# A change to a kernel

A Trainium2 kernel in raw Bass. Each change is traced through the code before it is run; then its result is given, and at the end why.

## The inputs

The reference program's inputs, by name, type and shape:

~~~text
x: float32 [64, 32, 512]
ctx_1024: float32 [64, 257, 512]
L0_xattn_ln_gamma: float32 [512]
L0_xattn_ln_beta: float32 [512]
L0_xattn_w_q: float32 [512, 1024]
L0_xattn_w_kv: float32 [512, 2048]
L0_xattn_w_out: float32 [1024, 512]
L0_xattn_b_out: float32 [512]
L0_xattn_gate: float32 [1]
L0_attn_W_Q: float32 [512, 512]
L0_attn_W_K: float32 [512, 512]
L0_attn_W_V: float32 [512, 512]
L0_ffn_w_gate: int32 [1536, 512]
L0_ffn_w_up: int32 [1536, 512]
L0_ffn_w_down: int32 [512, 1536]
~~~

## The kernel

This version passes the check below. Parts that the changes do not touch are left out, as marked.

~~~python
from contextlib import ExitStack
from dataclasses import dataclass
import concourse.bass as bass
from concourse import mybir
ALU = mybir.AluOpType
ACT = mybir.ActivationFunctionType
F32 = mybir.dt.float32
F32R = mybir.dt.float32r
AX_X = mybir.AxisListType.X
P = 128
EPS = 1e-5
class Count:
    def __init__(self, sem, per, credit=0):
        self.sem, self.per, self.credit = sem, per, credit
    def at(self, turn, n):
        first = turn if isinstance(turn, int) else turn.min_val
        assert first * self.per + self.credit + n > 0
        return turn * self.per + (self.credit + n)
class Chain:
    def __init__(self, eng, sem, turn, per, before=0):
        self.eng, self.sem, self.turn, self.per, self.n = eng, sem, turn, per, before
# ... lines 22 to 25 left out
class Scope:
    def __init__(self, nc, ctx, name):
        self.nc, self.ctx, self.name = nc, ctx, name
    def sb(self, name, shape, dt=F32):
        return self.ctx.enter_context(self.nc.sbuf_tensor(f"{self.name}_{name}", shape, dt, align_bytes=64))
    def pair(self, name, shape):
        return self.sb(name + "_hi", shape, F32R), self.sb(name + "_lo", shape, F32R)
    def psum(self):
        return self.ctx.enter_context(self.nc.psum_tensor(f"{self.name}_ps", [P, 8, 512], F32))
    def sem(self, name):
        return self.ctx.enter_context(self.nc.semaphore(f"{self.name}_{name}"))
    def count(self, name, per, credit=0):
        return Count(self.sem(name), per, credit)
def f32(ap):
    return ap.bitcast(F32)
# ... lines 41 to 44 left out
class WeightSplit:
    RING = 6
    def __init__(self, s, pieces, width, dt=F32, scale=1.0):
        self.pieces, self.scale = pieces, scale
# ... lines 49 to 56 left out
    def round(self, act, numbers):
        for n in numbers:
            act.wait_ge(self.loaded[n % self.RING], 16 * (n // self.RING + 1))
            act.activation(self.pieces[n][1], self.raw[n % self.RING][:, :], ACT.Copy, scale=self.scale)\
                .then_inc(self.hi_done, 1)
    def split(self, dve, numbers):
        for n in numbers:
            dve.wait_ge(self.loaded[n % self.RING], 16 * (n // self.RING + 1))
            dve.wait_ge(self.hi_done, n + 1)
            dve.scalar_tensor_tensor(self.pieces[n][2], self.raw[n % self.RING][:, :], self.scale,
# ... lines 67 to 72 left out
    chain.step(ins)
    dve.memset(shifted[:, 0:tiles], EPS)
    for i in range(tiles):
        ins = dve.bn_aggr(moments[:, i, :], stats[:, i, :])
    chain.step(ins)
    dve.tensor_tensor(shifted[:, 0:tiles], shifted[:, 0:tiles], moments[:, 0:tiles, 1], ALU.add)\
        .then_inc(asked.sem, 1)
def norm_scale(dve, dst, src, moments, rstd, tiles):
    for i in range(tiles):
# ... lines 82 to 88 stand in the diff
    N = TT * P
    TURNS = tokens // N
    with ExitStack() as ctx:
        s = Scope(nc, ctx, "q")
        w = s.pair("wq", [P, DC * inner])
        wsrc = wq.rearrange("(c p) n -> c p n", p=P)
        pieces = []
        for h in range(inner // dim):
            for c in range(DC):
                a = c * inner + h * dim
                pieces.append((wsrc[c, :, h * dim:(h + 1) * dim], w[0][:, a:a + dim], w[1][:, a:a + dim]))
        weights = WeightSplit(s, pieces, dim)
        wt = [t[:, :].rearrange("p (c n) -> p c n", c=DC) for t in w]
        xin, xn, xn2 = s.sb("xin", [P, TT, dim]), s.sb("xn", [P, TT, dim]), s.sb("xn2", [P, TT, dim])
        stats, moments = s.sb("stats", [P, TT, 6]), s.sb("moments", [P, TT, 2])
        shifted, rstd, power = s.sb("shifted", [P, TT]), s.sb("rstd", [P, TT]), s.sb("power", [P, TT])
        ident = s.sb("ident", [P, P])
        g, b = s.sb("gamma", [P, DC]), s.sb("beta", [P, DC])
        affine = s.sb("affine", [P, DC, N])
        xT = [s.pair(f"xT{i}", [P, DC, N]) for i in range(2)]
# ... lines 109 to 116 stand in the diff
        var_ready, rstd_done, power_set = s.count("var_ready", 2), s.count("rstd_done", 2), s.sem("power_set")
        turned, affine_done = s.count("turned", DC), s.count("affine_done", DC, 0)
        xhi_done, xlo_done = s.count("xhi_done", DC), s.count("xlo_done", DC)
        q_ready, q_done = s.count("q_ready", PAIRS), s.count("q_done", PAIRS)
        block = ctx.enter_context(nc.Block())
        @block.sync
        def _(sp):
            def load(tokens_of):
                sp.dma_start(xin[:, :, :], x[tokens_of, :].rearrange("(i p) d -> p i d", p=P))\
                    .then_inc(x_loaded.sem, 16)
            for i in range(TT):
                sp.dma_start(xin[:, i, :], x[i * P:(i + 1) * P, :]).then_inc(x_first[i], 16)
            sp.sem_inc(x_loaded.sem, 16)
            sp.dma_start(ident[:, :], identity).then_inc(once, 16)
            sp.dma_start(g[:, :], gamma).then_inc(once, 16)
            sp.dma_start(b[:, :], beta).then_inc(once, 16)
# ... lines 133 to 135 left out
            sp.dma_start(ahead.wk[:, :, :], ahead.wk_src).then_inc(early, 16)
            sp.dma_start(ahead.w_v[:, :, :], ahead.wv_src).then_inc(early, 16)
            sp.dma_start(ahead.raw_T[:, :, :], ahead.T_src).then_inc(early, 16)
            sp.dma_start(ahead.raw_n[:, :, :], ahead.n_src).then_inc(early, 16)
# ... lines 140 to 142 left out
            for done in q_stored:
                sp.wait_ge(done.sem, done.at(0, 16))
            sp.dma_start(ahead.q[:, :, :], q_dram[:, :, 0:P]).then_inc(early, 16)
# ... lines 146 to 164 left out
        def _(dve):
            def normalise(t, chain):
                if t > 0:
                    dve.wait_ge(x_loaded.sem, x_loaded.at(t, 16))
# ... lines 169 to 175 left out
            def split_x(t):
                if t == 0:
                    dve.wait_ge(once, 48)
# ... lines 179 to 190 left out
        def _(act):
            for done in q_stored:
                act.sem_inc(done.sem, 16)
            weights.round(act, range(len(pieces)))
            def high_x(t):
                for c in range(DC):
                    act.wait_ge(affine_done.sem, affine_done.at(t, c + 1))
                    act.activation(xT[t % 2][0][:, c, :], affine[:, c, :], ACT.Copy).then_inc(xhi_done.sem, 1)
            high_x(0)
            for t in range(TURNS):
                def store(m):
                    act.wait_ge(q_done.sem, q_done.at(t, 2 * m + 2))
                    act.dma_start(q_dram[:, 2 * m:2 * m + 2, t * N:t * N + N], q[:, 2 * m:2 * m + 2, :])\
                        .then_inc(q_stored[m].sem, 16)
                for j in range(PAIRS):
                    act.wait_ge(q_ready.sem, q_ready.at(t, j + 1))
                    if j % 2 == 0:
                        act.wait_ge(q_stored[j // 2].sem, q_stored[j // 2].at(t, 0))
                    act.activation(q[:, j, :], ps[:, 4 + j % 4, :], ACT.Copy, scale=scale).then_inc(q_done.sem, 1)
                    if j % 2 == 0 and j > 0:
                        store(j // 2 - 1)
# ... lines 212 to 219 stand in the diff
                pe.wait_ge(normed.sem, normed.at(t, 1))
                for c in range(DC):
                    if t > 0:
                        pe.wait_ge(affine_done.sem, affine_done.at(t - 1, c + 1))
                    for i in range(TT):
                        mm = pe.transpose(ps[:, c, i * P:(i + 1) * P], xn2[:, i, c * P:(c + 1) * P], ident[:, :])
                    mm.then_inc(turned.sem, 1)
            pe.wait_ge(once, 48)
            turn_x(0)
            for t in range(TURNS):
                for j in range(PAIRS):
                    if t > 0 or j >= 4:
                        pe.wait_ge(q_done.sem, q_done.at(t, j - 3))
                    if j == 5 and t + 1 < TURNS:
                        turn_x(t + 1)
                    for c in range(DC):
                        if t == 0 and j % 4 == 0:
                            pe.wait_ge(weights.lo_done, j + c + 1)
                        if j == 0:
                            pe.wait_ge(xlo_done.sem, xlo_done.at(t, c + 1))
# ... lines 240 to 246 stand in the diff
    tokens = q_dram.shape[2]
# ... lines 248 to 253 stand in the diff
    TILES = heads // HT
    BLOCKS = KT * P // SQ
    HE = inner // heads
    assert SK == KT * P + 1 and TILES == 4 and DC == 4 and KT == 2 and 2 * HE == P
    s = Scope(nc, ctx, "x")
    wk, w_v, q, raw_n, raw_T = ahead.wk, ahead.w_v, ahead.q, ahead.raw_n, ahead.raw_T
    fold = hw.fold
    mix = s.sb("mix", [P, DC, GB, heads * SQ])
    cn = [s.pair(f"cn{i}", [P, KT, dim]) for i in range(2)]
    cT = hw.cT
    prob = s.sb("prob", [P, TILES, SKE])
    pT = [s.pair(f"pT{i}", [P, KT, heads * SQ]) for i in range(2)]
    last_p = s.sb("last_p", [P, TILES, GB, SQ])
    last_v = s.sb("last_v", [P, inner])
    last_z, last_t = s.sb("last_z", [P, TILES, SQ]), s.sb("last_t", [P, TILES, SQ])
    own = s.sb("own", [P, GB])
    o = s.pair("o", [P, PAIRS // 2, P])
    blocks = s.sb("blocks", [P, BLOCKS, TILES, SQ])
    prob_T = s.sb("prob_T", [P, KT, heads * SQ])
    negmax, total, share = s.sb("negmax", [P, TILES]), s.sb("total", [P, TILES]), s.sb("share", [P, TILES])
    S_BANK, M_BANK = (0, 1, 2, 5), (6, 7)
    O_BANK = (6, 7)
# ... lines 276 to 281 stand in the diff
    nhi_done, Thi_done = s.count("nhi_done", GB), s.count("Thi_done", GB)
    nlo_done, Tlo_done = s.count("nlo_done", GB), s.count("Tlo_done", GB)
    fold_ready = s.count("fold_ready", PAIRS)
    fold_hi, fold_lo = s.count("fold_hi", 2 * PAIRS), s.count("fold_lo", 2 * PAIRS)
    scores_ready = s.count("scores_ready", GB * TILES)
    max_done, exp_done = s.count("max_done", GB * TILES), s.count("exp_done", GB * TILES)
    share_done, probs_ready = s.count("share_done", GB * TILES), s.count("probs_ready", GB * TILES)
    last_ready, last_turned = s.count("last_ready", GB), s.count("last_turned", 1)
    turned = s.count("turned", GB * TILES)
    moved = s.count("moved", 16 * HT * GB)
# ... lines 292 to 297 left out
    l_loaded, v_ready, v_copied, v_stored = s.sem("l_loaded"), s.sem("v_ready"), s.sem("v_copied"), s.sem("v_stored")
    all_last, lT = mix[0:B, 0, 0:2, :], mix[:, 1, 0, 0:DC * B].rearrange("p (c b) -> p c b", c=DC)
    slots = [wk[:, j, :] for j in range(PAIRS)]
    slots += [a[:, :, :].rearrange("p j n -> p (j n)")[:, h * dim:(h + 1) * dim] for a in (q, raw_T) for h in range(2)]
    RING, PIECES = len(slots), len(hw.pieces)
    w_loaded = [s.sem(f"w_loaded{i}") for i in range(RING)]
    w_hi_done, w_lo_done = s.sem("w_hi_done"), [s.sem("w_lo_pool"), s.sem("w_lo_dve")]
    def w_low(eng, numbers):
        for n in numbers:
            eng.wait_ge(w_hi_done, n + 1)
            eng.tensor_tensor(hw.pieces[n][2], slots[n % RING], f32(hw.pieces[n][1]), ALU.subtract)\
                .then_inc(w_lo_done[n % 2], 1)
# ... lines 310 to 315 stand in the diff
        def load_T(t, b):
            sp.dma_start(raw_T[:, :, :], ctx_T[t * GB + b].rearrange("(c p) k -> p c k", p=P)).then_inc(T_loaded.sem, 16)
        def load_n(t, b):
            sp.dma_start(raw_n[:, :, :], ahead.by_blocks(ctx_nat[t * GB + b, 0:KT * P, :]))\
                .then_inc(n_loaded.sem, 16)
        def exchange(t, b):
            sp.wait_ge(turned.sem, turned.at(t, (b + 1) * TILES))
            for g in range(HT):
                sp.dma_start(prob_T[:, :, g * P:(g + 1) * P],
                             blocks[g * SQ:(g + 1) * SQ, :, :, :].rearrange("p (m k) i n -> p m k (i n)", k=KT))\
                    .then_inc(moved.sem, 16)
        def load_q(t, ahead):
            sp.dma_start(q[:, :, :], q_dram[:, :, bass.ds((t + ahead) * P, P)]).then_inc(q_loaded.sem, 16)
        def load_v(t):
            sp.wait_ge(o_ready.sem, o_ready.at(t, 0))
            for g in range(HT):
                dst = last_v[g * SQ:g * SQ + GB, :].rearrange("b (i g e) -> b i g e", g=HT, e=HE)[:, :, g, :]
                src = v_dram[bass.ds(t * GB, GB), :].rearrange("b (i g e) -> b i g e", g=HT, e=HE)[:, :, g, :]
                sp.dma_start(dst, src).then_inc(v_loaded.sem, 16)
        def store_out(t, m):
            sp.wait_ge(o_lo_done.sem, o_lo_done.at(t, m + 1))
            for dst, src in zip((o_hi, o_lo), o):
                sp.dma_start(dst[4 * m:4 * m + 4, :, bass.ds(t * P, P)].rearrange("j p n -> p j n"), f32(src[:, :, :]))\
                    .then_inc(o_stored.sem, 16)
        def load_w(numbers):
            for n in numbers:
                if n == 0:
                    sp.wait_ge(fold_ready.sem, fold_ready.at(TURNS - 1, PAIRS))
                if n == PAIRS + 2:
# ... lines 345 to 347 left out
                sp.dma_start(slots[n % RING], hw.pieces[n][0]).then_inc(w_loaded[n % RING], 16)
        def turn(t, more):
            load_v(t)
            if more:
                sp.wait_ge(fold_ready.sem, fold_ready.at(t, PAIRS))
# ... lines 353 to 359 left out
            else:
                load_w(range(PAIRS // 2 + 1))
# ... lines 362 to 364 left out
            if not more:
                load_w(range(PAIRS // 2 + 1, PAIRS + 2))
# ... lines 367 to 373 left out
            if not more:
                load_w(range(PAIRS + 2, RING))
                first_loads(0)
                load_w(range(RING, RING + 4))
                first_loads(1)
            store_out(t, 0)
            if more:
                exchange(t, GB)
                sp.wait_ge(nlo_done.sem, nlo_done.at(t, GB + 1))
                load_n(t, GB + 1)
                sp.wait_ge(Tlo_done.sem, Tlo_done.at(t, GB + 3))
                load_T(t, GB + 3)
# ... lines 386 to 395 stand in the diff
        for b in range(2):
            sp.wait_ge(Tlo_done.sem, Tlo_done.at(0, b + 1))
            load_T(0, b + 1)
        exchange(0, 0)
        sp.wait_ge(nlo_done.sem, nlo_done.at(0, 1))
# ... lines 401 to 406 stand in the diff
        turn(TURNS - 1, False)
    def gpsimd(pool, first_bias):
        def low_T(t, b):
            pool.wait_ge(Thi_done.sem, Thi_done.at(t, b + 1))
            pool.tensor_tensor(cT[b % 2][1][:, :, 0:SK], raw_T[:, :, :], f32(cT[b % 2][0][:, :, 0:SK]),
                               ALU.subtract).then_inc(Tlo_done.sem, 1)
        def low_n(t, b):
            pool.wait_ge(nhi_done.sem, nhi_done.at(t, b + 1))
            pool.tensor_tensor(cn[b % 2][1][:, :, :], raw_n[:, :, :], f32(cn[b % 2][0][:, :, :]),
                               ALU.subtract).then_inc(nlo_done.sem, 1)
        def normalise(t, b):
            for i in range(TILES):
                pool.wait_ge(share_done.sem, share_done.at(t, b * TILES + i + 1))
# ... lines 420 to 424 left out
        def turn(t, more):
# ... lines 426 to 438 left out
            else:
                pool.wait_ge(scores_ready.sem, scores_ready.at(t, GB * TILES))
# ... lines 441 to 446 left out
        last.then_inc(cleared, 1)
        low_T(0, 0)
        low_T(0, 1)
        normalise(0, 0)
        low_n(0, 0)
        low_T(0, 2)
        with pool.Fori(0, TURNS - 1) as t:
            turn(t, True)
# ... lines 455 to 472 stand in the diff
                                   start=c == 0, stop=c == DC - 1)
                mm.then_inc(v_ready, 1)
        def score_tile(b, i):
            for c in range(DC):
                mm = three(pe, ps[:, S_BANK[i], 0:SKE], [a[:, c, b, i * P:(i + 1) * P] for a in fold],
# ... lines 478 to 484 stand in the diff
        def scores(t, b):
            pe.wait_ge(Tlo_done.sem, Tlo_done.at(t, b + 1))
            for i in range(TILES):
                pe.wait_ge(exp_done.sem, exp_done.at(t, (b - 1) * TILES + i + 1))
                score_tile(b, i)
# ... lines 490 to 495 stand in the diff
                pe.wait_ge(o_lo_done.sem, o_lo_done.at(t, 0))
            for k in range(KT):
                if c == 0:
                    pe.wait_ge(pT_lo.sem, pT_lo.at(t, b * KT + k + 1))
                mm = three(pe, ps[:, M_BANK[c % 2], :], [a[:, k, c * P:(c + 1) * P] for a in cn[b % 2]],
                           [a[:, k, :] for a in pT[b % 2]], k == 0, k == KT - 1)
            mm.then_inc(mixed.sem, 1)
        def out_half(t, m):
            for j in range(4 * m, 4 * m + 4):
# ... lines 505 to 512 left out
                if j == 0:
                    pe.wait_ge(v_loaded.sem, v_loaded.at(t, 16 * HT))
                    pe.wait_ge(last_kept.sem, last_kept.at(t, 1))
                for h in range(2):
                    n = 2 * j + h
                    mm = pe.matmul(out[h], last_v[:, n * HE:(n + 1) * HE],
                                   last_p[:, n // HT, :, :].rearrange("p b q -> p (b q)"), start=False, stop=True)
            mm.then_inc(o_ready.sem, 1)
        def turn(t, more):
# ... lines 522 to 528 left out
            if more:
                pe.wait_ge(exp_done.sem, exp_done.at(t, GB * TILES))
# ... lines 531 to 537 left out
            for c in range(DC):
                mix_chunk(t, 3, c)
            out_half(t, 0)
            if more:
                fold_pair(t, 1, 6)
                fold_pair(t, 1, 7)
                for i in range(TILES):
                    first_scores(t, 1, i)
            out_half(t, 1)
# ... lines 547 to 559 stand in the diff
    def vector(dve, first_bias):
        def row_max(t, b, i):
            dve.wait_ge(scores_ready.sem, scores_ready.at(t, b * TILES + i + 1))
            dve.tensor_reduce(negmax[:, i:i + 1], ps[:, S_BANK[i], 0:SK], AX_X, ALU.max, negate=True)\
                .then_inc(max_done.sem, 1)
        def invert(t, b, i):
            dve.wait_ge(exp_done.sem, exp_done.at(t, b * TILES + i + 1))
            dve.reciprocal(share[:, i:i + 1], total[:, i:i + 1]).then_inc(share_done.sem, 1)
        def turn_tiles(t, b, tiles):
            for i in tiles:
                dve.wait_ge(probs_ready.sem, probs_ready.at(t, b * TILES + i + 1))
                dve.transpose(blocks[:, :, i, :], prob[:, i, 0:KT * P].rearrange("p (k n) -> p k n", n=SQ))\
                    .then_inc(turned.sem, 1)
        def first_softmax(t, b):
            for i in range(TILES):
# ... lines 575 to 579 left out
            invert(t, b, TILES - 1)
            turn_tiles(t, b, (2, 3))
        def split_probs(t, b):
            for k in range(KT):
                dve.wait_ge(pT_hi.sem, pT_hi.at(t, b * KT + k + 1))
                dve.tensor_tensor(pT[b % 2][1][:, k, :], prob_T[:, k, :], f32(pT[b % 2][0][:, k, :]), ALU.subtract)\
                    .then_inc(pT_lo.sem, 1)
        def keep_mix(t, b, c):
            dve.wait_ge(mixed.sem, mixed.at(t, b * DC + c + 1))
            dve.tensor_copy(mix[:, c, b, :], ps[:, M_BANK[c % 2], :]).then_inc(mix_kept.sem, 1)
        def low_fold(t, ahead, j):
            for h in range(2):
# ... lines 592 to 598 stand in the diff
            dve.transpose(last_t[:, :, :], last_z[:, :, :]).then_inc(last_turned.sem, 1)
            dve.wait_ge(last_turned.sem, last_turned.at(t, 1))
            dve.wait_ge(o_ready.sem, o_ready.at(t, 0))
            dve.tensor_tensor(last_p[:, :, :, :],
                              last_t[:, :, :].rearrange("p i (b q) -> p i b q", b=1).to_broadcast([P, TILES, GB, SQ]),
                              own[:, :].rearrange("p (i b q) -> p i b q", i=1, q=1).to_broadcast([P, TILES, GB, SQ]),
                              ALU.mult).then_inc(last_kept.sem, 1)
        def low_out(t, m):
            dve.wait_ge(o_hi_done.sem, o_hi_done.at(t, m + 1))
            dve.tensor_tensor(o[1][:, :, :], ps[:, O_BANK[m], :].rearrange("p (j n) -> p j n", n=P),
                              f32(o[0][:, :, :]), ALU.subtract).then_inc(o_lo_done.sem, 1)
        def turn(t, more):
            row_max(t, 1, 0)
            row_max(t, 1, 1)
            split_probs(t, 0)
            invert(t, 1, 0)
            row_max(t, 1, 2)
            invert(t, 1, 1)
# ... lines 617 to 622 stand in the diff
            turn_tiles(t, 1, (1, 2, 3))
            keep_mix(t, 0, 2)
            keep_mix(t, 0, 3)
            row_max(t, 2, 0)
            row_max(t, 2, 1)
            invert(t, 2, 0)
            split_probs(t, 1)
            row_max(t, 2, 2)
            invert(t, 2, 1)
# ... lines 632 to 650 left out
            turn_tiles(t, 3, range(TILES))
# ... lines 652 to 672 left out
            low_out(t, 0)
            if more:
                low_fold(t, 1, 6)
                low_fold(t, 1, 7)
                first_softmax(t, GB)
            else:
                w_low(dve, range(9, 15, 2))
            low_out(t, 1)
            if not more:
# ... lines 682 to 692 stand in the diff
    def scalar(act, first_tanh):
        def high_T(t, b):
            act.wait_ge(T_loaded.sem, T_loaded.at(t, 16 * (b + 1)))
            if b >= 2:
                act.wait_ge(scores_ready.sem, scores_ready.at(t, (b - 1) * TILES))
            act.activation(cT[b % 2][0][:, :, 0:SK], raw_T[:, :, :], ACT.Copy).then_inc(Thi_done.sem, 1)
        def high_n(t, b):
            act.wait_ge(n_loaded.sem, n_loaded.at(t, 16 * (b + 1)))
            if b >= 2:
                act.wait_ge(mixed.sem, mixed.at(t, (b - 1) * DC))
            act.activation(cn[b % 2][0][:, :, :], raw_n[:, :, :], ACT.Copy).then_inc(nhi_done.sem, 1)
        def exps(t, b, tiles):
            for i in tiles:
                act.wait_ge(max_done.sem, max_done.at(t, b * TILES + i + 1))
                if b > 0:
                    act.wait_ge(turned.sem, turned.at(t, (b - 1) * TILES + i + 1))
                    if i == 0:
                        act.wait_ge(last_ready.sem, last_ready.at(t, b))
                act.activation(prob[:, i, 0:SK], ps[:, S_BANK[i], 0:SK], ACT.Exp,
                               bias=negmax[:, i:i + 1], accum_out=total[:, i:i + 1]).then_inc(exp_done.sem, 1)
        def high_probs(t, b):
            if b >= 2:
                act.wait_ge(mixed.sem, mixed.at(t, (b - 1) * DC))
            act.wait_ge(moved.sem, moved.at(t, 16 * HT * (b + 1)))
            for k in range(KT):
                act.activation(pT[b % 2][0][:, k, :], prob_T[:, k, :], ACT.Copy).then_inc(pT_hi.sem, 1)
        def high_fold(t, ahead, j):
# ... lines 720 to 726 stand in the diff
                act.wait_ge(w_loaded[n % RING], 16 * (n // RING + 1))
                if n == 0:
                    act.wait_ge(scores_ready.sem, scores_ready.at(TURNS - 1, GB * TILES))
                act.activation(hw.pieces[n][1], slots[n % RING], ACT.Copy).then_inc(w_hi_done, 1)
        def high_out(t, m):
            act.wait_ge(o_ready.sem, o_ready.at(t, m + 1))
            act.wait_ge(o_stored.sem, o_stored.at(t, 32 * m))
            act.activation(o[0][:, :, :], ps[:, O_BANK[m], :].rearrange("p (j n) -> p j n", n=P), ACT.Copy)\
                .then_inc(o_hi_done.sem, 1)
        def turn(t, more):
            exps(t, 1, (0,))
            high_probs(t, 0)
            exps(t, 1, (1, 2, 3))
            high_n(t, 1)
            high_T(t, 3)
            exps(t, 2, (0, 1))
            high_probs(t, 1)
            exps(t, 2, (2, 3))
            high_n(t, 2)
            exps(t, 3, range(TILES))
            if more:
                high_T(t, 4)
            high_probs(t, 2)
            high_n(t, 3)
            if more:
                for j in range(3):
                    high_fold(t, 1, j)
            high_probs(t, 3)
            if more:
                for j in range(3, 6):
                    high_fold(t, 1, j)
                high_T(t, 5)
# ... lines 759 to 761 left out
            if more:
                high_fold(t, 1, 6)
                high_fold(t, 1, 7)
                exps(t, GB, range(TILES))
                high_n(t, GB)
                high_T(t, GB + 2)
            else:
                w_high(range(RING, 16))
                first_tanh()
            high_out(t, 1)
            if not more:
# ... lines 773 to 789 stand in the diff
    def late_weights(dve):
        w_low(dve, range(17, PIECES, 2))
    return Programs(sync=sync, gpsimd=gpsimd, tensor=tensor, vector=vector, scalar=scalar), \
        AfterCross(mixed=mixed, turned=turned, last_ready=last_ready, o_stored=o_stored, w_lo_done=w_lo_done,
                   late_weights=late_weights, last=TURNS - 1, batches=GB)
class Ahead:
    def __init__(self, nc, ctx, ctx_nat, ctx_T, wkT, wv, turn):
        s = Scope(nc, ctx, "e")
        B, SK, dim = ctx_nat.shape
        inner = wv.shape[1]
        DC, PAIRS, KT = dim // P, inner // P, SK // P
        self.start = aligned(nc.sbuf_base)
        self.wk, self.wk_src = s.sb("wk", [P, PAIRS, dim]), wkT.rearrange("(j p) d -> p j d", p=P)
        self.w_v, self.wv_src = s.sb("wv", [P, DC, inner]), wv.rearrange("(c p) n -> p c n", p=P)
        self.raw_T, self.T_src = s.sb("raw_T", [P, DC, SK]), ctx_T[0].rearrange("(c p) k -> p c k", p=P)
        self.raw_n = s.sb("raw_n", [P, KT, dim])
        self.n_src = self.by_blocks(ctx_nat[0, 0:KT * P, :])
        self.q = s.sb("q", [P, PAIRS, turn])
# ... lines 808 to 810 left out
class HeadWeights:
    def __init__(self, nc, ctx, out_w, wqkv, pairs, group, keys):
        dim = out_w.shape[1]
        per = dim // P
        s = Scope(nc, ctx, "w")
# ... lines 816 to 825 left out
        self.pieces = [(src, hi, lo) for src, (hi, lo) in zip(pieces, places)]
# ... lines 827 to 833 left out
        self.nc, self.name, self.at = nc, name, aligned(start)
# ... lines 835 to 839 left out
        self.at = aligned(self.at + size)
# ... lines 841 to 843 left out
def heads_and_mlp(nc, ctx, ps, ident, start, cross, ahead, hw, x, bias, gate, o_hi, o_lo, x2, identity, same_token, wg, wu, wd, out, scale):
    tokens, dim = x.shape
    PAIRS, DC, TT = o_hi.shape[0], dim // P, 4
    TURNS = tokens // (TT * P)
# ... lines 848 to 851 left out
    s = Scope(nc, ctx, "a")
    wo, w3 = hw.wo, hw.w3
# ... lines 854 to 864 left out
    oT = [None, area.pair("oT1", [P, PAIRS, P])]
# ... lines 866 to 871 left out
    oT[0] = area.pair("oT0", [P, PAIRS, P])
# ... lines 873 to 884 left out
    on_ahead, on_space = Area(nc, "f", ahead.start), [Area(nc, "f" + n, o) for n, o in zip(("hi", "lo"), hw.start)]
    on_turned = Area(nc, "ft", hw.turned_start)
    w_g, w_u = [on_ahead.pair("wg0", [P, DC, dim])], [on_ahead.pair("wu0", [P, DC, dim])]
    raw = [on_ahead.sb(f"raw{i}", [P, dim], mybir.dt.int32) for i in range(6)]
    assert on_ahead.at <= hw.start[0]
# ... lines 890 to 911 left out
    for n, count in enumerate((2, 4, HC - 6)):
# ... lines 913 to 917 left out
    Y, Q, XT, K, OUT, V, VT, DOTS = 0, 0, 1, 2, 2, 3, 3, 4
    once, power_set, tanh_done, bias_done = s.sem("once"), s.sem("power_set"), s.sem("tanh_done"), s.sem("bias_done")
# ... lines 920 to 937 left out
    m = Scope(nc, ctx, "f")
# ... lines 939 to 941 left out
    m_x_loaded, y_loaded = m.count("x_loaded", 16), m.count("y_loaded", 16)
# ... lines 943 to 951 left out
    M_XT, GATE, UP = 4, 4, 5
# ... lines 953 to 964 left out
    def first_loads(sp, part):
        c, last = cross, cross.last
# ... lines 967 to 972 left out
        if part == 1:
            sp.wait_ge(c.mixed.sem, c.mixed.at(last, c.mixed.per))
            for dst, src in ((mask[:, :], same_token), (gated_bias[:, :], bias.partition_broadcast(P)),
                             (gate_b[:, :], gate.partition_broadcast(P))):
                sp.dma_start(dst, src).then_inc(once, 16)
    def load(sp, t, i):
        n = t * (TT * P) + i * P
        for dst, src in zip(oT[i % 2], (o_hi, o_lo)):
# ... lines 981 to 983 left out
    def sync(sp):
        def step(t, i):
            if tile_of(t, i) == 10:
                for done in x2_stored:
                    sp.wait_ge(done.sem, done.at(1, 0))
                load_rows(m_xn, 0, m_x_loaded)
            if there(t, i + 2) and i >= 0:
                sp.wait_ge(y_ready.sem, y_ready.at(t, i + 1))
                sp.wait_ge(x1_done.sem, x1_done.at(t, i + 1))
                if tile_of(t, i) == 0:
                    sp.wait_ge(cross.o_stored.sem, cross.o_stored.at(cross.last + 1, 0))
# ... lines 995 to 1003 left out
        def load_w(numbers):
            for n in numbers:
                if n == 0:
                    for done in cross.w_lo_done:
                        sp.wait_ge(done, len(hw.pieces) // 2)
# ... lines 1009 to 1015 left out
        def load_rows(dst, of_turn, done):
            sp.dma_start(dst[:, :, :], x2[bass.ds(of_turn * N, N), :].rearrange("(i p) d -> p i d", p=P))\
                .then_inc(done.sem, 16)
        def turn(t, more):
            sp.wait_ge(stored.sem, stored.at(t, 0))
            load_rows(y, t, y_loaded)
            if tile_of(t, 0) == 0:
                load_w(range(FIRST + RING, len(pieces)))
                for done in x2_stored:
                    sp.wait_ge(done.sem, done.at(TURNS, 0))
# ... lines 1026 to 1046 left out
    def gpsimd(pool):
# ... lines 1048 to 1070 left out
        pool.sem_inc(x2_done.sem, 4)
        for done in x2_stored:
            pool.sem_inc(done.sem, 16)
# ... lines 1074 to 1079 left out
    def tensor(pe):
        def project(t, i, k, bank, done):
            for c in range(DC):
                mm = three(pe, ps[:, bank, :], [a[:, c * P:(c + 1) * P] for a in xT],
                           [a[c] for a in w3[k]], c == 0, c == DC - 1)
            mm.then_inc(done.sem, 1)
        def step(t, i):
            if tile_of(t, i) == 0:
                add_out(t, 1, DOTS)
            if there(t, i):
                pe.wait_ge(normed.sem, normed.at(t, i + 1))
                for c in range(DC):
                    mm = pe.transpose(ps[:, XT, c * P:(c + 1) * P], xn[:, 0, c * P:(c + 1) * P], ident[:, :])
                mm.then_inc(x_turned.sem, 1)
# ... lines 1094 to 1126 left out
        def weights_done(pieces):
            for done in cross.w_lo_done:
                pe.wait_ge(done, pieces // 2)
        def add_out(t, i, bank):
            pe.wait_ge(in_loaded[i % 2].sem, in_loaded[i % 2].at(t, 48 * (i // 2 + 1)))
            for j in range(PAIRS):
                mm = three(pe, ps[:, bank, :], [a[:, j, :] for a in oT[i % 2]], [a[j] for a in wo], j == 0, j == PAIRS - 1)
            mm.then_inc(y_ready.sem, 1)
        def turn_v(t, i):
            pe.wait_ge(vT_done.sem, vT_done.at(t, i))
            for u in range(G):
                mm = pe.transpose(ps[:, VT, u * P:(u + 1) * P], vT[:, u * P:(u + 1) * P], ident[:, :])
            mm.then_inc(v_turned.sem, 1)
        def products(t, i, bank):
            pe.wait_ge(qT_done.sem, qT_done.at(t, i))
            pe.wait_ge(kT_done.sem, kT_done.at(t, i))
            for u in range(G):
                for r in range(R):
                    g = slice(r * HD, (r + 1) * HD)
                    mm = pe.matmul(ps[:, bank + r, u * P:(u + 1) * P], kT[g, u * P:(u + 1) * P],
                                   qT[g, u * P:(u + 1) * P], start=True, stop=True)
                    if u == G - 1:
                        mm.then_inc(dots_ready.sem, 1)
        def weighted(t, i):
            pe.wait_ge(masked.sem, masked.at(t, R * i))
            pe.wait_ge(rows_done.sem, rows_done.at(t, i))
            for u in range(G):
                for r in range(R):
                    to = ps[r * HD:(r + 1) * HD, OUT, :].rearrange("p (h g t) -> p h g t", g=G, t=GT)
                    mm = pe.matmul(to[:, :, u, :], v_rows[:, u, r, :], weights[:, r, u * P:(u + 1) * P],
                                   start=True, stop=True)
            mm.then_inc(out_ready.sem, 1)
        def turn_rows(of_turn, c, bank):
# ... lines 1160 to 1163 left out
            for i in range(TT):
                mm = pe.transpose(ps[:, bank, i * P:(i + 1) * P], m_xn[:, i, c * P:(c + 1) * P], ident[:, :])
            mm.then_inc(m_turned.sem, 1)
        def first(t):
            return isinstance(t, int) and t == 0
        def gate_up(t, k, half):
# ... lines 1170 to 1175 left out
            w, bank, done = ((w_g, GATE, gate_ready), (w_u, UP, up_ready))[half]
            n, col = k // PER, slice(k % PER * P, k % PER * P + P)
            for c in range(DC):
                if k == 0 and half == 0:
                    pe.wait_ge(m_xlo.sem, m_xlo.at(t, c + 1))
                mm = three(pe, ps[:, bank + 2 * (k % 2), :], [a[:, c, col] for a in w[n]],
                           [a[:, c, :] for a in m_xT], c == 0, c == DC - 1)
            mm.then_inc(done.sem, 1)
        def down(t, k):
# ... lines 1185 to 1189 left out
            for i in range(TT):
                mm = three(pe, ps[:, i, :], [a[:, i * P:(i + 1) * P] for a in h[k % 2]],
                           [a[:, :] for a in w_d[k]], k == 0, k == HC - 1)
                if k == HC - 1:
                    mm.then_inc(sum_ready.sem, 1)
            if k < HC - 1:
                mm.then_inc(down_done.sem, 1)
# ... lines 1197 to 1222 left out
        weights_done(PAIRS)
# ... lines 1224 to 1228 left out
    def first_tanh(act):
        act.wait_ge(once, 48)
        act.activation(tanh_b[:, :], gate_b[:, :], ACT.Tanh).then_inc(tanh_done, 1)
    def scalar(act):
        def step(t, i):
            if there(t, i):
                act.wait_ge(x_turned.sem, x_turned.at(t, i + 1))
                act.activation(xT[0][:, :], ps[:, XT, :], ACT.Copy).then_inc(xhi_done.sem, 1)
# ... lines 1237 to 1244 left out
            if there(t, i):
                for src, shift, done in ((ks, k_shift, k_exp), (qs, q_shift, q_exp)):
                    act.wait_ge(shift.sem, shift.at(t, i + 1))
                    act.activation(src[:, :], src[:, :], ACT.Exp).then_inc(done.sem, 1)
                    if tile_of(t, i) == LAST:
                        high_rows(0, 2 if src is ks else 3, XT)
        def keep_v(t, i):
            act.wait_ge(v_turned.sem, v_turned.at(t, i))
            act.activation(v_rows[:, :, :, :], ps[:, VT, :].rearrange("p (g r e) -> p g r e", g=G, r=R), ACT.Copy)\
                .then_inc(rows_done.sem, 1)
        def first_high(numbers):
            for n in numbers:
                scaled = raw[n % RING][:, :].bitcast(F32)
                act.wait_ge(w_loaded[n % RING], 16 * (n // RING + 1))
                act.activation(scaled, raw[n % RING][:, :], ACT.Copy, scale=scale).then_inc(first_scaled, 1)
                act.wait_ge(first_scaled, n + 1)
                act.activation(pieces[n][1], scaled, ACT.Copy).then_inc(first_hi, 1)
        def high_w(numbers):
            for n in numbers:
                act.wait_ge(w_loaded[n % RING], 16 * (n // RING + 1))
                act.activation(pieces[n][1], raw[n % RING][:, :], ACT.Copy, scale=scale).then_inc(w_hi, 1)
        def high_rows(of_turn, c, bank):
            act.wait_ge(m_turned.sem, m_turned.at(of_turn, c + 1))
            act.activation(m_xT[0][:, c, :], ps[:, bank, :], ACT.Copy).then_inc(m_xhi.sem, 1)
        def turn(t, more):
            for k in range(HC):
# ... lines 1271 to 1279 left out
                act.activation(h[k % 2][0][:, :], h32[:, :], ACT.Copy).then_inc(hhi_done.sem, 1)
                if tile_of(t, 0) == 0:
                    high_w(LATER.get(k, ()))
# ... lines 1283 to 1285 left out
        act.sem_inc(rows_done.sem, 1)
        act.sem_inc(stored.sem, 16)
# ... lines 1288 to 1292 left out
    def first_bias(dve):
        dve.wait_ge(once, 48)
        dve.wait_ge(tanh_done, 1)
        dve.tensor_scalar(gated_bias[:, :], gated_bias[:, :], tanh_b[:, 0:1], None, ALU.mult).then_inc(bias_done, 1)
    def vector(dve):
# ... lines 1298 to 1329 left out
        def step(t, i, chain):
# ... lines 1331 to 1352 left out
            if there(t, i + 1):
                dve.wait_ge(rstd_done.sem, rstd_done.at(t, n + 1))
                norm_scale(dve, xn, src, moments, rstd, 1).then_inc(normed.sem, 1)
                if tile_of(t, n) == 0:
                    cross.late_weights(dve)
# ... lines 1358 to 1409 left out
        def low_w(numbers):
            for n in numbers:
                dve.wait_ge(w_hi, n - FIRST + 1)
                dve.scalar_tensor_tensor(pieces[n][2], raw[n % RING][:, :], scale, f32(pieces[n][1]), ALU.mult,
                                         ALU.subtract).then_inc(w_lo, 1)
        def turn(t, more, chain, heads):
            for k in range(HC):
# ... lines 1417 to 1425 left out
                if heads and k == 0:
                    normalise(TURNS - 1, TT - 1, heads)
# ... lines 1428 to 1430 left out
                if heads and k == 1:
# ... lines 1432 to 1435 left out
                if heads and k == 0:
# ... lines 1437 to 1440 left out
                if heads:
                    low_w(LATER.get(k, ()))
# ... lines 1443 to 1449 left out
        dve.sem_inc(o_done.sem, 2)
        dve.sem_inc(y_done.sem, 1)
# ... lines 1452 to 1489 left out
def build(nc, x, ctx_nat, ctx_T, last_T, gamma, beta, wq, wkT, wv, w_out, b_out, gate, aq, ak, av, wg, wu, wd,
          identity, same_token, out):
    tokens, dim = x.shape
    inner = wq.shape[1]
    B = ctx_nat.shape[0]
    def scratch(name, shape, dt=F32):
        return nc.dram_tensor(name, shape, dt, kind="Internal").ap()
    q_dram = scratch("q", [P, inner // P, tokens])
    o_hi, o_lo = (scratch(n, [inner // P, P, tokens]) for n in ("o_hi", "o_lo"))
    v_dram = scratch("v", [B, inner])
    x2 = scratch("x2", [tokens, dim])
# ... lines 1501 to 1512 stand in the diff
            wg, wu, wd, out, 1.0 / 127.0)
        block = ctx.enter_context(nc.Block())
        @block.sync
        def _(sp):
            cross.sync(sp, lambda part: first_loads(sp, part))
            late.sync(sp)
        @block.gpsimd
        def _(pool):
            cross.gpsimd(pool, lambda: first_rows(pool))
            late.gpsimd(pool)
        @block.tensor
        def _(pe):
            cross.tensor(pe)
            late.tensor(pe)
        @block.vector
        def _(dve):
            cross.vector(dve, lambda: first_bias(dve))
            late.vector(dve)
        @block.scalar
        def _(act):
            cross.scalar(act, lambda: first_tanh(act))
            late.scalar(act)
def kernel(**inputs):
# ... lines 1536 to 1539 left out
    B, SQ, dim = a["x"].shape
    inner = a["L0_xattn_w_q"].shape[1]
    ctx = a["ctx_1024"]
    w_kv = a["L0_xattn_w_kv"]
    heads = 16
    laid = {
        "x": a["x"].reshape(B * SQ, dim),
        "ctx_nat": ctx,
        "ctx_T": ctx.transpose(0, 2, 1),
        "last_T": ctx[:, -1, :].T,
        "gamma": a["L0_xattn_ln_gamma"].reshape(-1, P).T,
        "beta": a["L0_xattn_ln_beta"].reshape(-1, P).T,
        "wq": a["L0_xattn_w_q"],
        "wkT": w_kv[:, :inner].T,
        "wv": w_kv[:, inner:],
# ... lines 1555 to 1563 left out
        "identity": np.eye(P, dtype=np.float32),
        "same_token": np.kron(np.ones((heads, heads), np.float32), np.eye(P // heads, dtype=np.float32)),
# ... lines 1566 to 1570 left out
    out = nc.dram_tensor("out", [B * SQ, dim], F32, kind="ExternalOutput").ap()
    build(nc, out=out, **aps)
    r = run_bass_kernel_spmd(nc, [laid], core_ids=[0])
    return r.results[0]["out"].reshape(B, SQ, dim)
~~~

## The check

Each version is built for the chip and then run in the instruction-level simulator with its race detector on. The run must end, and the outputs must be finite and agree with the reference within bounds. A version can fail by a data race, a semaphore race, a deadlock, NaN or inf, wrong values, a read of memory that it has not written, or a refusal by the build. The simulator fills memory that was never written with NaN and refuses most reads of bytes that still belong to an earlier tile.

## Change 1, to the kernel above

~~~diff
--- before.py
+++ after.py
@@ -82,7 +82,7 @@
         ins = dve.tensor_scalar(dst[:, i, :], src[:, i, :], moments[:, i, 0:1], rstd[:, i:i + 1],
                                 ALU.subtract, ALU.mult)
     return ins
-def project_queries(nc, ahead, x, gamma, beta, wq, q_dram, identity, scale):
+def project_queries(nc, ahead, q_stored, x, gamma, beta, wq, q_dram, identity, scale):
     tokens, dim = x.shape
     inner = wq.shape[1]
     DC, PAIRS, TT = dim // P, inner // P, 4
@@ -109,8 +109,7 @@
         q = s.sb("q", [P, PAIRS, N])
         ps = s.psum()
         x_first = [s.sem(f"x_first{i}") for i in range(TT)]
-        once, x_loaded, q_stored = s.sem("once"), s.count("x_loaded", 16), [s.count(f"q_stored{m}", 16, 16)
-                                                                               for m in range(PAIRS // 2)]
+        once, x_loaded = s.sem("once"), s.count("x_loaded", 16)
         normed, early = s.count("normed", 1), s.sem("early")
         DVE_STEPS, SCALED = 5, 3
         dve_chain = s.sem("dve_chain")
@@ -212,8 +211,6 @@
                     if j == 5 and t + 1 < TURNS:
                         high_x(t + 1)
                 store(PAIRS // 2 - 1)
-            for done in q_stored:
-                act.wait_ge(done.sem, 16 * TURNS + 16)
         @block.tensor
         def _(pe):
             def turn_x(t):
@@ -240,7 +237,7 @@
                         mm = three(pe, ps[:, 4 + j % 4, :], [a[:, c, j * P:(j + 1) * P] for a in wt],
                                    [a[:, c, :] for a in xT[t % 2]], c == 0, c == DC - 1)
                     mm.then_inc(q_ready.sem, 1)
-def cross_attention(nc, ctx, ps, ident, hw, ahead, ctx_nat, ctx_T, last_T, q_dram, v_dram, o_hi, o_lo, identity, heads):
+def cross_attention(nc, ctx, ps, ident, hw, ahead, q_stored, ctx_nat, ctx_T, last_T, q_dram, v_dram, o_hi, o_lo, identity, heads):
     B, SK, dim = ctx_nat.shape
     inner = v_dram.shape[1]
     DC, PAIRS = dim // P, inner // P
@@ -248,6 +245,7 @@
     SQ = tokens // B
     GB = P // SQ
     TURNS = B // GB
+    Q_TURNS = tokens // (4 * P)
     KT = SK // P
     SKE = SK + 1
     HT = P // SQ
@@ -276,6 +274,8 @@
     A, B2, C = (0, 1), (2, 5), (3, 4)
     FOLD_BANK = (A, B2, C, A, B2, C, C, B2)
     FOLD_AFTER = {3: 2, 4: 4, 5: 6, 6: 12, 7: 10}
+    FIRST_FOLD_BANK = (A, B2, C, M_BANK, A, B2, C, M_BANK)
+    FIRST_FOLD_AFTER = {4: 2, 5: 4, 6: 6, 7: 8}
     once, cleared = s.sem("once"), s.sem("cleared")
     q_loaded, v_loaded = s.count("q_loaded", 16), s.count("v_loaded", 16 * HT)
     n_loaded, T_loaded = s.count("n_loaded", 16 * GB), s.count("T_loaded", 16 * GB)
@@ -310,6 +310,10 @@
     def place(h):
         at = h % HT * TILES + h // HT
         return slice(at * SQ, (at + 1) * SQ)
+    def fold_order(ahead, j):
+        if ahead:
+            return FOLD_BANK[j], FOLD_AFTER.get(j, 0)
+        return FIRST_FOLD_BANK[j], FIRST_FOLD_AFTER.get(j, 0)
     def of_head(a, h):
         return a[:, :, :, h * SQ:(h + 1) * SQ].rearrange("p c b n -> p (c b) n")
     def sync(sp, first_loads):
@@ -386,10 +390,10 @@
             else:
                 load_w(range(RING + 4, PIECES))
             store_out(t, 1)
+        for done in (q_loaded, T_loaded, n_loaded):
+            sp.sem_inc(done.sem, 16)
         sp.dma_start(ident[:, :], identity).then_inc(once, 16)
         sp.dma_start(lT, last_T.rearrange("(c p) b -> p c b", p=P)).then_inc(l_loaded, 16)
-        for done in (T_loaded, q_loaded, n_loaded):
-            sp.sem_inc(done.sem, 16)
         for g in range(HT):
             sp.dma_start(own[g * SQ:(g + 1) * SQ, :], identity[0:SQ, 0:GB]).then_inc(once, 16)
         sp.wait_ge(cleared, 1)
@@ -401,6 +405,8 @@
         load_n(0, 1)
         sp.wait_ge(Tlo_done.sem, Tlo_done.at(0, 3))
         load_T(0, 3)
+        for done in q_stored:
+            sp.wait_ge(done.sem, done.at(Q_TURNS, 0))
         sp.wait_ge(v_stored, 16)
         with sp.Fori(0, TURNS - 1) as t:
             turn(t, True)
@@ -455,18 +461,20 @@
         turn(TURNS - 1, False)
     def tensor(pe):
         def fold_pair(t, ahead, j):
+            banks, after = fold_order(ahead, j)
             if j == 0:
                 pe.wait_ge(q_loaded.sem, q_loaded.at(t, 16 * (ahead + 1)))
-            if j in FOLD_AFTER:
-                pe.wait_ge(fold_lo.sem, fold_lo.at(t, 2 * PAIRS * ahead + FOLD_AFTER[j]))
+            if after:
+                pe.wait_ge(fold_lo.sem, fold_lo.at(t, 2 * PAIRS * ahead + after))
             for c in range(DC):
                 for h in range(2):
                     r = slice(h * HE, (h + 1) * HE)
-                    mm = pe.matmul(ps[:, FOLD_BANK[j][h], c * P:(c + 1) * P], wk[r, j, c * P:(c + 1) * P],
+                    mm = pe.matmul(ps[:, banks[h], c * P:(c + 1) * P], wk[r, j, c * P:(c + 1) * P],
                                    q[r, j, :], start=True, stop=True)
             mm.then_inc(fold_ready.sem, 1)
         def last_values():
             pe.wait_ge(l_loaded, 16)
+            pe.wait_ge(fold_lo.sem, fold_lo.at(0, 2 * PAIRS))
             for h in range(2):
                 for c in range(DC):
                     mm = pe.matmul(ps[0:B, M_BANK[h], :], lT[:, c, :], w_v[:, c, h * 512:(h + 1) * 512],
@@ -478,7 +486,7 @@
                            [a[:, c, :] for a in cT[b % 2]], c == 0, c == DC - 1)
             mm.then_inc(scores_ready.sem, 1)
         def first_scores(t, ahead, i):
-            pe.wait_ge(fold_lo.sem, fold_lo.at(t, 2 * PAIRS * ahead + (8, 8, 16, 16)[i]))
+            pe.wait_ge(fold_lo.sem, fold_lo.at(t, 2 * PAIRS * ahead + ((8, 8, 16, 16) if ahead else (10, 10, 12, 16))[i]))
             if i == 0:
                 pe.wait_ge(Tlo_done.sem, Tlo_done.at(t, GB * ahead + 1))
             score_tile(0, i)
@@ -490,6 +498,8 @@
         def mix_chunk(t, b, c):
             if c == 0:
                 pe.wait_ge(nlo_done.sem, nlo_done.at(t, b + 1))
+            if b == 0 and c == 0:
+                pe.wait_ge(v_copied, 1)
             if b > 0 or c >= 2:
                 pe.wait_ge(mix_kept.sem, mix_kept.at(t, b * DC + c - 1))
             else:
@@ -547,13 +557,11 @@
         pe.sem_inc(o_ready.sem, 2)
         for j in range(PAIRS):
             fold_pair(0, 0, j)
-            if j == 2:
-                last_values()
         pe.wait_ge(once, 16)
         pe.wait_ge(cleared, 1)
         for i in range(TILES):
             first_scores(0, 0, i)
-        pe.wait_ge(v_copied, 1)
+        last_values()
         with pe.Fori(0, TURNS - 1) as t:
             turn(t, True)
         turn(TURNS - 1, False)
@@ -592,7 +600,7 @@
                 n = 2 * j + h
                 dve.wait_ge(fold_hi.sem, fold_hi.at(t, 2 * PAIRS * ahead + n + 1))
                 hi, lo = (of_head(a, n) for a in fold)
-                dve.tensor_tensor(lo, ps[:, FOLD_BANK[j][h], :].rearrange("p (c n) -> p c n", n=SQ), f32(hi),
+                dve.tensor_tensor(lo, ps[:, fold_order(ahead, j)[0][h], :].rearrange("p (c n) -> p c n", n=SQ), f32(hi),
                                   ALU.subtract).then_inc(fold_lo.sem, 1)
         def keep_last(t):
             dve.wait_ge(last_ready.sem, last_ready.at(t, GB))
@@ -617,6 +625,7 @@
             row_max(t, 1, 3)
             invert(t, 1, 2)
             invert(t, 1, 3)
+            dve.wait_ge(v_stored, 16)
             keep_mix(t, 0, 0)
             turn_tiles(t, 1, (0,))
             keep_mix(t, 0, 1)
@@ -682,11 +691,10 @@
                 first_bias()
                 w_low(dve, (15,))
         dve.sem_inc(o_lo_done.sem, 2)
-        dve.wait_ge(once, 16 + 16 * HT)
         for j in range(PAIRS):
             low_fold(0, 0, j)
         first_softmax(0, 0)
-        dve.wait_ge(v_stored, 16)
+        dve.wait_ge(once, 16 + 16 * HT)
         with dve.Fori(0, TURNS - 1) as t:
             turn(t, True)
         turn(TURNS - 1, False)
@@ -720,7 +728,7 @@
             act.wait_ge(fold_ready.sem, fold_ready.at(t, PAIRS * ahead + j + 1))
             for h in range(2):
                 act.activation(of_head(fold[0], 2 * j + h),
-                               ps[:, FOLD_BANK[j][h], :].rearrange("p (c n) -> p c n", n=SQ), ACT.Copy)\
+                               ps[:, fold_order(ahead, j)[0][h], :].rearrange("p (c n) -> p c n", n=SQ), ACT.Copy)\
                     .then_inc(fold_hi.sem, 1)
         def w_high(numbers):
             for n in numbers:
@@ -773,17 +781,18 @@
                 w_high(range(16, PIECES))
         act.sem_inc(o_stored.sem, 32)
         high_T(0, 0)
-        high_fold(0, 0, 0)
+        for j in range(PAIRS):
+            high_fold(0, 0, j)
         high_T(0, 1)
-        for j in range(1, PAIRS):
-            high_fold(0, 0, j)
+        exps(0, 0, range(TILES))
+        for done in q_stored:
+            act.wait_ge(done.sem, done.at(Q_TURNS, 0))
+        high_n(0, 0)
+        high_T(0, 2)
         act.wait_ge(v_ready, 2)
         act.activation(all_last, ps[0:B, M_BANK[0]:M_BANK[0] + 2, :], ACT.Copy).then_inc(v_copied, 1)
         act.wait_ge(v_copied, 1)
         act.dma_start(v_dram.rearrange("b (h n) -> b h n", h=2), all_last).then_inc(v_stored, 16)
-        exps(0, 0, range(TILES))
-        high_n(0, 0)
-        high_T(0, 2)
         with act.Fori(0, TURNS - 1) as t:
             turn(t, True)
         turn(TURNS - 1, False)
@@ -1501,12 +1510,14 @@
     HEADS = 16
     with ExitStack() as ctx:
         ahead = Ahead(nc, ctx, ctx_nat, ctx_T, wkT, wv, P)
-        project_queries(nc, ahead, x, gamma, beta, wq, q_dram, identity, (inner // HEADS) ** -0.5)
+        r = Scope(nc, ctx, "r")
+        q_stored = [r.count(f"q_stored{m}", 16, 16) for m in range(inner // P // 2)]
+        project_queries(nc, ahead, q_stored, x, gamma, beta, wq, q_dram, identity, (inner // HEADS) ** -0.5)
         hw = HeadWeights(nc, ctx, w_out, (aq, ak, av), inner // P, 4, ctx_T.shape[2] + 1)
         s = Scope(nc, ctx, "s")
         ident, ps = s.sb("ident", [P, P]), s.psum()
         start = nc.sbuf_base
-        cross, after = cross_attention(nc, ctx, ps, ident, hw, ahead, ctx_nat, ctx_T, last_T, q_dram, v_dram, o_hi, o_lo,
+        cross, after = cross_attention(nc, ctx, ps, ident, hw, ahead, q_stored, ctx_nat, ctx_T, last_T, q_dram, v_dram, o_hi, o_lo,
                                        identity, HEADS)
         late, (first_loads, first_rows, first_tanh, first_bias) = heads_and_mlp(
             nc, ctx, ps, ident, start, after, ahead, hw, x, b_out, gate, o_hi, o_lo, x2, identity, same_token,
~~~

### Trace

1. The diff in order, sizes from the asserts (DC=4, PAIRS=8, HT=4, SQ=32, GB=4, KT=2, SK=257, SKE=258).
- `project_queries`: takes `q_stored` from outside; the final act wait `16 * TURNS + 16` is deleted.
- `cross_attention`: gains `q_stored`, `Q_TURNS`, `FIRST_FOLD_BANK`, `FIRST_FOLD_AFTER` and `fold_order`.
- sync: `q_loaded`, `T_loaded`, `n_loaded` incremented earlier; q_stored waits added before `v_stored`.
- tensor: fold banks and waits; `last_values` after `first_scores`, with a fold_lo wait; new thresholds; `v_copied` wait moved into `mix_chunk`.
- vector: banks of `low_fold`; `v_stored` wait before `keep_mix(t, 0, 0)`; `once` wait after the first softmax.
- scalar: all folds before `high_T(0, 1)`; exps, q_stored waits, `high_n`, `high_T(0, 2)`, then the v copy and store.
- build: scope `r` with four semaphores in the outer context.

2. Counts of q_stored. `act.sem_inc(done.sem, 16)`, then one store of 16 per turn. The new waits are `done.at(Q_TURNS, 0)` = 16*Q_TURNS + 16. `Q_TURNS = tokens // (4 * P)` equals the former `TURNS` with TT=4, so the values match the deleted wait. Full multiples of 16 are awaited, which is what the Trainium skill (DMA page) requires. Within the first block, act waits `q_stored[j // 2].at(t, 0)` before refilling, so only one store per semaphore is in flight. Semaphores now live in `r`, outside the inner ExitStack, so no later semaphore can take their number.

3. Which bytes can the last stores still be reading while the second block runs? Let S0 be the end of `ahead`. The first scope holds wq 32768; the split ring (its allocation is left out, six pieces of 2048 by `RING = 6` and width dim) 12288, to 45056; xin/xn/xn2 24576, to 69632; small tiles to 70656; affine 8192, to 78848; xT 32768, to 111616; q 16384, to 128000. So the old `q` sits at about 111616..128000.

4. The new layout. HeadWeights' body is left out, but fold must hold [4,4,512] fp32 twice, 65536, and cT four tiles of 4128, about 16512, both live in the first turn: about 82048. The 20 weight pieces of 2048 in hi and lo need 81920, and `w_high` waits for the last scores before writing them, which points to an overlay. ident 512 ends near 82560; mix 32768 ends near 115328; cn 16384 ends near 131712; prob begins there. Old q therefore overlaps the tail of mix (c=3) and cn up to 128000.

5. Who writes those bytes first? cn hi: act `high_n(0, 0)`, after the added act q_stored waits. cn lo: pool `low_n`, after `nhi_done`. raw_n is in `ahead`. mix: `lT` is at c=1, about 90752, below 111616, though sync writes it with no q_stored wait; `all_last` is at c=0 and is written after act's waits. `keep_mix` on dve first waits `v_stored`, whose DMA act issues after its q_stored waits. prob, prob_T, blocks and pT begin at or beyond 131712, above 128000. fold, cT and ident lie below 82560. The pool memsets before `cleared` are left out; nothing printed puts one in mix or cn. Closed on the printed lines.

6. DRAM. `ahead.q` is loaded in the first block after every semaphore reached 32, the turn 0 store. Later columns are read by `load_q` only inside `turn`, and sync now waits for all four semaphores before `sp.Fori`. v_dram is read by `load_v`, also after sync's `v_stored` wait.

7. Fold banks in the prologue. j=0 (0,1), j=1 (2,5), j=2 (3,4), j=3 (6,7), none needing a wait. j=4 reuses (0,1) at fold_lo 2; j=5 (2,5) at 4; j=6 (3,4) at 6; j=7 (6,7) at 8. Pair j finishes at fold_lo 2j+2, so 2, 4, 6, 8 match pairs 0, 1, 2, 3. The hi read precedes each lo read by `fold_hi`, so act has left the bank as well. `high_fold` and `low_fold` both use `fold_order(ahead, j)[0][h]`, the same banks as PE.

8. First scores. Tile i reads heads 4i..4i+3, so needs fold_lo 4, 8, 12, 16. Its bank is 0, 1, 2, 5: banks 0 and 1 last held pair 4 (done at 10); bank 2 held pair 5, head 10 (done at 11); bank 5 head 11 (done at 12). Thresholds 10, 10, 12, 16 cover both needs. With `ahead` true, (8, 8, 16, 16) and `FOLD_BANK` stay as they were.

9. `last_values` on banks 6, 7: pairs 3 and 7 used them; `fold_lo.at(0, 16)` waits for all. It now runs after the scores and needs `l_loaded` and w_v only. Act copies the banks at `v_ready` 2. The next PE writer is `mix_chunk(0, 0, 0)`, which waits `v_copied` 1; chunk 1 on bank 7 follows in PE order. Scores(t, 1) use banks 0, 1, 2, 5. The parts of PE's `turn` before its first mix are left out.

10. Does dropping the early dve `v_stored` wait expose lT or all_last? `keep_mix(t, 0, 0)` writes mix c=0, b=0, part of all_last; `keep_mix(t, 0, 1)` writes over lT at c=1. The wait for `v_stored` 16 stands before both, and v_stored implies v_copied, then v_ready, hence PE's reads of lT. Later turns meet 16 at once.

11. Deadlock search. Act: folds need PE fold_ready; PE needs fold_lo up to 8 from dve, which needs act's hi of earlier pairs only. `high_T(0, 1)` needs sync's load after Tlo_done 1, from pool `low_T(0, 0)`. Pool then does `low_T(0, 1)` and `normalise`, while act does exps after dve row_max. `high_T(0, 2)` needs T_loaded 48 (issued after Tlo_done 2) and scores_ready 4. Then v_ready 2, from PE, which at that point waits on nothing further of act's. Sync's exchange needs turned 4 and its `load_n(0, 1)` needs `nlo_done` 1, both available before act's v part. No cycle.

12. Moved `once` on dve: `own` is first read by `keep_last`, inside `turn`, after the wait for 80. `low_fold` and the printed parts of the first softmax read no DMA-loaded tile from that group. The sem_incs moved up on sync precede every load on the same semaphores, so the first thresholds of 16 stand for the early loads. PE's wait for `once` 16 could be met by mixed increments, but ident is not read by any printed cross line of PE, and the order of those DMAs is unchanged.

13. In-flight turns of other engines: act's `all_last` output is ordered before its store by `act.wait_ge(v_copied, 1)`. Four more long-lived semaphores add little. M_BANK is defined before `FIRST_FOLD_BANK`.

14. Nothing found fails. The riskiest access is the overwrite of old `q` by `cn` and by mix c=3 while the last stores read it; act's q_stored waits ahead of `high_n(0, 0)`, carried to dve by `v_stored`, close it. The remaining doubt is in the omitted pool memsets and HeadWeights layout. The forecast is a pass.

Verdict before the run: it passes the check (chance of passing: 84 in 100).

### Result

The version failed with a semaphore race.

~~~text
SemaphoreRace: PE (I-2109) waits for semaphore $130 x_once >= 16, which can be met by SP (I-1139) (incremented it to 16) and also by SP (I-1144) (incremented it to 80): on hardware the wait may pass after either.
~~~

## Trying a fix

Step 12 saw that mixed increments could meet PE's wait, but excused it because `ident` is not read there. The check judges the wait itself. `x_once` gets 16 from the `ident` load (I-1139 brings it to 16) and 16 from each of the HT = 4 `own` loads; I-1144 brings it to 80. Before the change, dve waited for 80 ahead of `low_fold`, and PE's `fold_pair(0, 0, 4)` waited on `fold_lo`, so all five increments preceded PE's wait. Moving the dve wait behind `first_softmax(0, 0)` removed that order. The `own` increments are now ordered neither after PE's wait nor after the `ident` increment. PE must count all five: 16 + 16 * HT. That keeps the dve wait where the change put it. The other printed `once` wait in `cross_attention`, on dve, already counts 80.

~~~diff
--- before.py
+++ after.py
@@ -558,5 +558,5 @@
         for j in range(PAIRS):
             fold_pair(0, 0, j)
-        pe.wait_ge(once, 16)
+        pe.wait_ge(once, 16 + 16 * HT)
         pe.wait_ge(cleared, 1)
         for i in range(TILES):
~~~

At 80 the wait counts every increment of `x_once`, so none is left over to race with it. Sync issues all five loads before its wait for `cleared` and on printed lines needs nothing of PE for them, so no cycle arises; no space or semaphore is added. The remaining risk is a second fault that this message hid, chiefly where the old `q` stores may still read bytes that left-out lines reuse. That risk looks small. Chance of passing: 85 in 100.

The patched version passed the check.

The run confirms that a count of 80 removes the semaphore race and that nothing behind it fails this check; the patched version was not run on a chip. The patch cures the fault with more order than needed: PE's first scores wait for four `own` loads that no printed PE line reads. It also takes back part of the move on dve: `first_softmax(0, 0)` needs PE's first scores, so of the two only the folds can still go ahead of those loads. The try says that PE must count all five increments, but that is one choice: a separate semaphore for the `ident` load would also remove the ambiguity, and the wait for 80 could stand after `last_values()`.

## Why change 1 failed

The rule behind the message: a wait must not be satisfiable by different increments, unless increments ordered before it already meet it, or those that it does not count are ordered after it or after those that it counts. Before the change the order came through `fold_lo`: `FOLD_AFTER = {3: 2, ...}` made PE wait from pair 3 on for dve's `low_fold`, which stood behind dve's wait for the total.

On a chip the wait proves nothing about `ident`: the Trainium skill's DMA page says that completions of DMAs sharing one semaphore can fill the count early. The printed PE reads of `ident` come in `late.tensor`, behind `last_kept`, which dve raises after its wait for 80. No printed line therefore reads it early; harm is not run and stays unclear, since parts of PE's turn are left out.

The trace in hindsight. Step 12 reached the exact place and closed it wrongly: "PE's wait for `once` 16 could be met by mixed increments, but ident is not read by any printed cross line of PE, and the order of those DMAs is unchanged." It treated the ambiguity as harmless without a reader, although the check lists "a semaphore race" as a failure in itself. Issue order of the DMAs does not settle completion order either.

The step also judged the move of the dve wait only by readers of the loaded data. It named PE's wait on the same semaphore, but did not see that the old position of the dve wait had put all five increments before it. Step 14's "Nothing found fails" falls with it. The bank, threshold and byte sums of steps 4, 7 and 8 recount correctly on their stated assumptions, and the patched version showed no second fault.

To carry over. When a wait for a shared DMA semaphore's total is moved later, look for other engines that wait for a partial count of that semaphore and were ordered behind the total through the moved wait. If the increments ordered before such a wait then no longer meet it, and those that it does not count are ordered neither after the wait nor after those that it counts, it fails this check, even if no early read of the data follows.
